# Step order of the fused attention and FFN pipeline reworked, with the v1 transposes of chunks 0 and 1 given another PSUM bank

A Trainium2 kernel in raw Bass, reviewed for correctness before it was run.

## The reference

~~~python
import numpy as np
import jax
import jax.numpy as jnp
def _softmax(x, axis=-1):
    return jax.nn.softmax(x, axis=axis)
def _gelu(x):
    return jax.nn.gelu(x, approximate=True)
def _silu(x):
    return jax.nn.silu(x)
def _sigmoid(x):
    return jax.nn.sigmoid(x)
def _layernorm(x, axis=-1, eps=1e-05):
    m = jnp.mean(x, axis=axis, keepdims=True)
    v = jnp.var(x, axis=axis, keepdims=True)
    return (x - m) / jnp.sqrt(v + eps)
def _scatter_add(tgt, idx, src, axis=0):
    return tgt.at[idx].add(src)
def _segment_sum(src, seg, n):
    return jax.ops.segment_sum(src, seg, n)
kernel_name = 'mk_seq_postln_d1_jaxref_r4_62a1d0'
def setup_inputs(seed: int=0):
    np.random.seed(seed)
    _w = jnp.asarray
    def _L0_attn_setup():
        import jax, jax.numpy as jnp
        import numpy as np
        import math
        B = 2
        D_MODEL = 512
        L_MAX = 1024
        FILTER_ORDER = 64
        EMB_DIM = 3
        SHORT_K = 3
        def _pos_emb(L):
            t = jnp.linspace(0.0, 1.0, L)[:, None]
            t_resc = jnp.linspace(0.0, L - 1.0, L)
            w = 2.0 * math.pi * t_resc / L
            bands = (EMB_DIM - 1) // 2
            f = jnp.linspace(0.0001, bands - 1.0, bands)
            ang = f[None, :] * w[:, None]
            z = jnp.concatenate([t, jnp.cos(ang), -jnp.sin(ang)], axis=-1)
            return (z, t)
        def _filter_k(L, w0, b0, freq, w1, b1, w2, b2, w3):
            z, t = _pos_emb(L)
            h = jnp.sin(freq * (z @ w0.T + b0))
            h = jnp.sin(freq * (h @ w1.T + b1))
            h = jnp.sin(freq * (h @ w2.T + b2))
            h = h @ w3.T
            max_decay = math.log(0.01) / 0.3
            min_decay = math.log(0.01) / 1.5
            deltas = jnp.linspace(min_decay, max_decay, h.shape[-1])
            decay = jnp.exp(-t * jnp.abs(deltas)[None, :])
            return (h * decay).T
        def _fftconv(u, k, bias):
            L = u.shape[-1]
            n = 2 * L
            k_f = jnp.fft.rfft(k, n=n) / n
            u_f = jnp.fft.rfft(u, n=n)
            y = jnp.fft.irfft(u_f * k_f, n=n, norm='forward')[..., :L]
            return y + u * bias[:, None]
        key = jax.random.key(seed)
        ks = jax.random.split(key, 16)
        D = D_MODEL
        def n(k, shape, scale=0.02):
            return jax.random.normal(k, shape, dtype=jnp.float32) * scale
        return {'x': jax.random.normal(ks[0], (B, L_MAX, D), dtype=jnp.float32), 'in_proj_w': n(ks[1], (3 * D, D)), 'in_proj_b': n(ks[2], (3 * D,)), 'short_w': n(ks[3], (3 * D, 1, SHORT_K), 0.3), 'short_b': n(ks[4], (3 * D,), 0.1), 'mlp_w0': n(ks[5], (FILTER_ORDER, EMB_DIM), 0.5), 'mlp_b0': n(ks[6], (FILTER_ORDER,), 0.5), 'sin_freq': jnp.ones((1, FILTER_ORDER), dtype=jnp.float32), 'mlp_w1': n(ks[7], (FILTER_ORDER, FILTER_ORDER), 0.1), 'mlp_b1': n(ks[8], (FILTER_ORDER,), 0.1), 'mlp_w2': n(ks[9], (FILTER_ORDER, FILTER_ORDER), 0.1), 'mlp_b2': n(ks[10], (FILTER_ORDER,), 0.1), 'mlp_w3': n(ks[11], (D, FILTER_ORDER), 0.1), 'filter_bias': jax.random.normal(ks[12], (D,), dtype=jnp.float32), 'out_proj_w': n(ks[13], (D, D)), 'out_proj_b': n(ks[14], (D,))}
    _L0_attn_in = _L0_attn_setup()
    def _L0_ffn_setup():
        import jax, jax.numpy as jnp
        import numpy as np
        DIM = 512
        HID = 1408
        ZERO_POINT = 128.0
        def _qlinear(x, wq, scale):
            W = (wq.astype(jnp.float32) - ZERO_POINT) * scale[:, None]
            return jnp.einsum('bsd,hd->bsh', x, W)
        key = jax.random.key(seed)
        ks = jax.random.split(key, 7)
        B, S = (4, 512)
        sg = jax.random.uniform(ks[1], (HID,)) * (0.02 / np.sqrt(DIM)) + 0.0001
        su = jax.random.uniform(ks[3], (HID,)) * (0.02 / np.sqrt(DIM)) + 0.0001
        sd = jax.random.uniform(ks[5], (DIM,)) * (0.02 / np.sqrt(HID)) + 0.0001
        return {'x': jax.random.normal(ks[0], (B, S, DIM), dtype=jnp.float32), 'wq_gate': jax.random.randint(ks[2], (HID, DIM), 0, 64, dtype=jnp.int32), 's_gate': sg, 'wq_up': jax.random.randint(ks[4], (HID, DIM), 0, 64, dtype=jnp.int32), 's_up': su, 'wq_down': jax.random.randint(ks[6], (DIM, HID), 0, 64, dtype=jnp.int32), 's_down': sd}
    _L0_ffn_in = _L0_ffn_setup()
    _d = {'L0_attn_x': _L0_attn_in['x'], 'L0_attn_in_proj_w': _L0_attn_in['in_proj_w'], 'L0_attn_in_proj_b': _L0_attn_in['in_proj_b'], 'L0_attn_short_w': _L0_attn_in['short_w'], 'L0_attn_short_b': _L0_attn_in['short_b'], 'L0_attn_mlp_w0': _L0_attn_in['mlp_w0'], 'L0_attn_mlp_b0': _L0_attn_in['mlp_b0'], 'L0_attn_sin_freq': _L0_attn_in['sin_freq'], 'L0_attn_mlp_w1': _L0_attn_in['mlp_w1'], 'L0_attn_mlp_b1': _L0_attn_in['mlp_b1'], 'L0_attn_mlp_w2': _L0_attn_in['mlp_w2'], 'L0_attn_mlp_b2': _L0_attn_in['mlp_b2'], 'L0_attn_mlp_w3': _L0_attn_in['mlp_w3'], 'L0_attn_filter_bias': _L0_attn_in['filter_bias'], 'L0_attn_out_proj_w': _L0_attn_in['out_proj_w'], 'L0_attn_out_proj_b': _L0_attn_in['out_proj_b'], 'L0_ffn_wq_gate': _L0_ffn_in['wq_gate'], 'L0_ffn_s_gate': _L0_ffn_in['s_gate'], 'L0_ffn_wq_up': _L0_ffn_in['wq_up'], 'L0_ffn_s_up': _L0_ffn_in['s_up'], 'L0_ffn_wq_down': _L0_ffn_in['wq_down'], 'L0_ffn_s_down': _L0_ffn_in['s_down']}
    _x0 = _d['L0_attn_x']
    _d['L0_attn_x'] = jax.random.normal(jax.random.fold_in(jax.random.key(seed), 1), (8, 512, 512), dtype=_x0.dtype)
    del _x0
    return _d
def reference(L0_attn_x, L0_attn_in_proj_w, L0_attn_in_proj_b, L0_attn_short_w, L0_attn_short_b, L0_attn_mlp_w0, L0_attn_mlp_b0, L0_attn_sin_freq, L0_attn_mlp_w1, L0_attn_mlp_b1, L0_attn_mlp_w2, L0_attn_mlp_b2, L0_attn_mlp_w3, L0_attn_filter_bias, L0_attn_out_proj_w, L0_attn_out_proj_b, L0_ffn_wq_gate, L0_ffn_s_gate, L0_ffn_wq_up, L0_ffn_s_up, L0_ffn_wq_down, L0_ffn_s_down):
    def _L0_attn_ref(x, in_proj_w, in_proj_b, short_w, short_b, mlp_w0, mlp_b0, sin_freq, mlp_w1, mlp_b1, mlp_w2, mlp_b2, mlp_w3, filter_bias, out_proj_w, out_proj_b):
        import jax, jax.numpy as jnp
        import numpy as np
        import math
        B = 2
        D_MODEL = 512
        L_MAX = 1024
        FILTER_ORDER = 64
        EMB_DIM = 3
        SHORT_K = 3
        def _pos_emb(L):
            t = jnp.linspace(0.0, 1.0, L)[:, None]
            t_resc = jnp.linspace(0.0, L - 1.0, L)
            w = 2.0 * math.pi * t_resc / L
            bands = (EMB_DIM - 1) // 2
            f = jnp.linspace(0.0001, bands - 1.0, bands)
            ang = f[None, :] * w[:, None]
            z = jnp.concatenate([t, jnp.cos(ang), -jnp.sin(ang)], axis=-1)
            return (z, t)
        def _filter_k(L, w0, b0, freq, w1, b1, w2, b2, w3):
            z, t = _pos_emb(L)
            h = jnp.sin(freq * (z @ w0.T + b0))
            h = jnp.sin(freq * (h @ w1.T + b1))
            h = jnp.sin(freq * (h @ w2.T + b2))
            h = h @ w3.T
            max_decay = math.log(0.01) / 0.3
            min_decay = math.log(0.01) / 1.5
            deltas = jnp.linspace(min_decay, max_decay, h.shape[-1])
            decay = jnp.exp(-t * jnp.abs(deltas)[None, :])
            return (h * decay).T
        def _fftconv(u, k, bias):
            L = u.shape[-1]
            n = 2 * L
            k_f = jnp.fft.rfft(k, n=n) / n
            u_f = jnp.fft.rfft(u, n=n)
            y = jnp.fft.irfft(u_f * k_f, n=n, norm='forward')[..., :L]
            return y + u * bias[:, None]
        Bn, L, D = x.shape
        u = x @ in_proj_w.T + in_proj_b
        u = jnp.transpose(u, (0, 2, 1))
        uc = jax.lax.conv_general_dilated(u, short_w, window_strides=(1,), padding=[(SHORT_K - 1, SHORT_K - 1)], feature_group_count=3 * D, dimension_numbers=('NCH', 'OIH', 'NCH'))
        uc = uc[..., :L] + short_b[None, :, None]
        x0, x1, v = jnp.split(uc, 3, axis=1)
        k = _filter_k(L, mlp_w0, mlp_b0, sin_freq, mlp_w1, mlp_b1, mlp_w2, mlp_b2, mlp_w3)
        v = v * x1
        v = _fftconv(v, k, filter_bias)
        y = v * x0
        y = jnp.transpose(y, (0, 2, 1))
        return y @ out_proj_w.T + out_proj_b
    def _L0_ffn_ref(x, wq_gate, s_gate, wq_up, s_up, wq_down, s_down):
        import jax, jax.numpy as jnp
        import numpy as np
        DIM = 512
        HID = 1408
        ZERO_POINT = 128.0
        def _qlinear(x, wq, scale):
            W = (wq.astype(jnp.float32) - ZERO_POINT) * scale[:, None]
            return jnp.einsum('bsd,hd->bsh', x, W)
        gate = _qlinear(x, wq_gate, s_gate)
        gate = jax.nn.silu(gate)
        up = _qlinear(x, wq_up, s_up)
        return _qlinear(gate * up, wq_down, s_down)
    x = L0_attn_x
    x = _layernorm(x + _L0_attn_ref(x, L0_attn_in_proj_w, L0_attn_in_proj_b, L0_attn_short_w, L0_attn_short_b, L0_attn_mlp_w0, L0_attn_mlp_b0, L0_attn_sin_freq, L0_attn_mlp_w1, L0_attn_mlp_b1, L0_attn_mlp_w2, L0_attn_mlp_b2, L0_attn_mlp_w3, L0_attn_filter_bias, L0_attn_out_proj_w, L0_attn_out_proj_b), axis=-1)
    x = _layernorm(x + _L0_ffn_ref(x, L0_ffn_wq_gate, L0_ffn_s_gate, L0_ffn_wq_up, L0_ffn_s_up, L0_ffn_wq_down, L0_ffn_s_down), axis=-1)
    return x
_drawn_inputs = setup_inputs
def setup_inputs(seed=0):
    import zlib
    import numpy as np
    out = dict(_drawn_inputs(seed))
    spreads = {'L0_attn_sin_freq': (1.0, 0.6)}
    factors = {'L0_attn_in_proj_b': 8.0,
     'L0_attn_mlp_w0': 2.982,
     'L0_attn_mlp_b1': 8.0,
     'L0_attn_mlp_b2': 8.0,
     'L0_attn_filter_bias': 6.667,
     'L0_attn_out_proj_b': 3.006,
     'L0_ffn_s_gate': 5.956,
     'L0_ffn_s_up': 6.626,
     'L0_ffn_s_down': 3.072}
    for name, (base, spread) in spreads.items():
        noise = np.random.default_rng([zlib.crc32(name.encode()), seed]).standard_normal(out[name].shape)
        drawn = base * np.exp(spread * noise) if base else spread * noise
        out[name] = jnp.asarray(drawn.astype(out[name].dtype))
    for name, factor in factors.items():
        out[name] = (out[name] * factor).astype(out[name].dtype)
    return out
~~~

## The kernel before

This version passed the check below.

Parts that the change does not touch are left out, as marked.

~~~python
from contextlib import ExitStack
import concourse.bass as bass
from concourse import mybir
P = 128
NSEQ, L, D = 8, 512, 512
HID = 1408
TB = L // P
CB = D // P
HB = HID // P
TAPS = 3
ORDER = 64
EPS = 1e-5
ZERO_POINT = 128.0
V, X1, X0 = 0, 1, 2
COLS = {V: 2, X1: 1, X0: 0}
MAGIC = 12582912.0
TWO_PI = 6.283185307179586
TWO_PI_HI = 6.28125
PI_BELOW = 3.1415925
F32 = mybir.dt.float32
F32R = mybir.dt.float32r
F16 = mybir.dt.float16
BF16 = mybir.dt.bfloat16
I32 = mybir.dt.int32
ALU = mybir.AluOpType
ACT = mybir.ActivationFunctionType
def plan(i, attn, prev, ffn, tail):
    steps = [("ip", 0, V), ("conv", 0, V), ("ip", 0, X1)] * attn
    steps += [("dn", -2, HB - 1)] * tail
    steps += [("conv", 0, X1), ("v1", 0)] * attn
    steps += [("tp", -1, 0), ("ptsplit", -1, 0)] * prev
    steps += [("ip", 0, X0), ("conv", 0, X0)] * attn
    steps += [("iv", -1, 0), ("tp", -1, 1), ("ptsplit", -1, 1), ("iv", -1, 1), ("z", -1), ("resid", -1)] * prev
    steps += [("tv", 0), ("vsplit", 0), ("fw", 0)] * attn
    steps += [("ln2", -2, 0), ("ln2", -2, 1), ("norm2", -2, 0), ("norm2", -2, 1)] * tail
    steps += [("prod", 0, 0), ("prod", 0, 1), ("prod", 0, 2)] * attn
    steps += [("op", -1, tb) for tb in range(TB)] * prev
    ln1 = [("ln1", -1, 0), ("ln1", -1, 1)] * prev
    norm1 = [("norm1", -1, 0), ("norm1", -1, 1)] * prev
    x2t = [step for tb in range(TB) for step in (("x2t", -1, tb), ("x2split", -1, tb))] * ffn
    if not attn:
        steps += ln1 + norm1 + x2t
        for j in range(HB if ffn else 0):
            steps += [("gu", -1, j)] + [("dn", -1, j - 1)] * (j > 0) + [("h", -1, j)]
        return steps
    steps += [("ip", 1, V), ("conv", 1, V), ("ip", 1, X1), ("conv", 1, X1), ("v1", 1), ("ip", 1, X0),
              ("tp", 0, 0), ("ptsplit", 0, 0)] + ln1[:1]
    steps += [("conv", 1, X0), ("iv", 0, 0)] + ln1[1:]
    steps += [("tp", 0, 1), ("ptsplit", 0, 1)] + norm1 + [("iv", 0, 1), ("z", 0), ("tv", 1), ("vsplit", 1), ("fw", 1)]
    steps += [("prod", 1, 0)] + x2t + [("prod", 1, 1)]
    steps += [("gu", -1, 0)] * ffn + [("prod", 1, 2)]
    steps += [("h", -1, 0), ("gu", -1, 1), ("dn", -1, 0), ("h", -1, 1)] * ffn
    def gate_up(j):
        return [("gu", -1, j)] * ffn
    def hidden(j):
        return [("h", -1, j)] * ffn
    def downs(j):
        return [("dn", -1, j)] * ffn
    for c, (a, b, k, e, f) in ((2, (2, 3, 4, None, 5)), (3, (6, 7, 8, 9, 10))):
        steps += [("ip", c, V), ("conv", c, V)] + downs(a - 1) + gate_up(a)
        steps += [("ip", c, X1)] + hidden(a) + [("conv", c, X1), ("v1", c), ("tp", c - 1, 0), ("ptsplit", c - 1, 0)]
        steps += downs(a) + [("ip", c, X0), ("conv", c, X0)] + gate_up(b) + [("iv", c - 1, 0)] + hidden(b)
        steps += [("tp", c - 1, 1), ("ptsplit", c - 1, 1)] + downs(b) + gate_up(k) + [("iv", c - 1, 1), ("z", c - 1)]
        if c == CB - 1 and i != NSEQ - 1:
            steps += [("xt", 0, 0), ("xsplit", 0, 0)] + hidden(k) + [("xt", 0, 1), ("xsplit", 0, 1)]
            steps += downs(k) + [("xt", 0, 2), ("xsplit", 0, 2), ("xt", 0, 3), ("xsplit", 0, 3)]
        else:
            steps += hidden(k)
            if c == CB - 1:
                steps += downs(k)
        if c == CB - 1:
            steps += gate_up(e) + [("tv", c), ("vsplit", c)] + hidden(e) + downs(e)
        else:
            steps += [("tv", c), ("vsplit", c)] + downs(k)
        steps += [("fw", c), ("prod", c, 0)] + gate_up(f) + [("prod", c, 1)] + hidden(f) + [("prod", c, 2)]
    return steps
PRODUCTS = [
    [(2, 2, 0), (2, 1, 1)],
    [(0, 2, 0), (0, 2, 1)],
    [(0, 2, 2), (0, 1, 3)],
]
FIRST_TO_TARGET = {(2, 2, 0), (0, 2, 0)}
STEPS_BEFORE = [[0, 2], [5, 7], [10, 13]]
SUMS_BEFORE = [[None, 0], [None, 1], [2, 3]]
PROD_STEPS, IM_SUMS = 16, 4
BANK_B_READ, BANK_A_READ = 4, 15
def build(nc, x, win, wout, wg, wu, wd, fwd, shifted, inv, decay, z_pos, w0, w1, w2, w3, net_cols, fbias,
          conv_w, conv_cols, gate_cols, up_cols, down_row, out_row, identity, out):
    ctx = ExitStack()
    with ctx:
        def sb(name, shape, dt):
            return ctx.enter_context(nc.sbuf_tensor(name, shape, dt))
        def sem(name):
            return ctx.enter_context(nc.semaphore(name))
# ... lines 95 to 112 left out
        xT_hi, xT_lo = (sb(f"xT_{n}", [P, CB, L], F32R) for n in ("hi", "lo"))
        cv = [sb("conv_v", [P, L], F32), sb("conv_x1", [P, L], F32)]
        cx0 = [sb(f"conv_x0_{n}", [P, L], F32) for n in range(2)]
        vT_hi, vT_lo = (sb(f"vT_{n}", [P, TB, P], F32R) for n in ("hi", "lo"))
        by_re = sb("by_re", [P, 2 * TB, P], F32)
        by_im = sb("by_im", [P, 2 * TB, P], F32)
        tmp = [sb(f"tmp_{n}", [P, 4, P], F32) for n in range(2)]
        pT_hi, pT_lo = (sb(f"pT_{n}", [P, 4, P], F32R) for n in ("hi", "lo"))
        z_hi, z_lo = (sb(f"z_{n}", [P, CB, L], F32R) for n in ("hi", "lo"))
        x2 = sb("x2", [P, TB, D], F32)
        x2T_hi, x2T_lo = (sb(f"x2T_{n}", [P, CB, L], F16) for n in ("hi", "lo"))
        hid = sb("hid", [P, L], F32)
        res_extra = sb("res_extra", [P, D], F32)
        residual = [x_tile[:, 0, :], x_tile[:, 1, :], hid[:, :], res_extra[:, :]]
        hid_hi, hid_lo = (sb(f"hid_{n}", [P, L], F32R) for n in ("hi", "lo"))
        stats = sb("stats", [P, 2, TB, 6], F32)
        mean_gap, mean_twice, square_sum, var_eps = (
            sb(n, [P, 2, TB], F32) for n in ("mean_gap", "mean_twice", "square_sum", "var_eps"))
        rstd = sb("rstd", [P, 2, TB], F32)
        shift = sb("shift", [P, 2, TB], F32)
        down = [ctx.enter_context(nc.psum_tensor(f"down{n}", [P, D], F32)) for n in range(TB)]
        gate_ps = ctx.enter_context(nc.psum_tensor("gate_ps", [P, L], F32))
        up_ps = ctx.enter_context(nc.psum_tensor("up_ps", [P, L], F32))
        bank = [ctx.enter_context(nc.psum_tensor(f"attn{n}", [P, 512], F32)) for n in range(2)]
        proj_bank = [{V: bank[0], X1: gate_ps, X0: up_ps}] * 2 + [{V: bank[0], X1: bank[1], X0: bank[1]}] * 2
        x2t_bank = [gate_ps, up_ps, gate_ps, up_ps]
        consts_in, taps_in, late_in = sem("consts_in"), sem("taps_in"), sem("late_in")
        decay_in = sem("decay_in")
        staged = [sem(f"staged{n}") for n in range(TB)]
        x_in = [sem(f"x_in{n}") for n in range(2)]
        res_in = [sem(f"res_in{n}") for n in range(TB)]
        stored = [sem(f"stored{n}") for n in range(TB)]
        stage_hi, stage_used, int_used = sem("stage_hi"), sem("stage_used"), sem("int_used")
        bias_step, half_set = sem("bias_step"), sem("half_set")
        net_mm, net_step, net_sin = sem("net_mm"), sem("net_step"), sem("net_sin")
        k_mm, k_done, filt_mm, filt_done = sem("k_mm"), sem("k_done"), sem("filt_mm"), sem("filt_done")
        xt_ready, ip_ready, tv_ready, fw_ready = sem("xt_ready"), sem("ip_ready"), sem("tv_ready"), sem("fw_ready")
        tp_ready, iv_ready, op_ready = sem("tp_ready"), sem("iv_ready"), sem("op_ready")
        xt_hi_done, xt_lo_done = sem("xt_hi_done"), sem("xt_lo_done")
        tap2_done, tap1_done, conv_done, v1_done = sem("tap2_done"), sem("tap1_done"), sem("conv_done"), sem("v1_done")
        vt_hi_done, vt_lo_done = sem("vt_hi_done"), sem("vt_lo_done")
        prod_step, im_sum = sem("prod_step"), sem("im_sum")
        spec_done = sem("spec_done")
        pt_hi_done, pt_lo_done = sem("pt_hi_done"), sem("pt_lo_done")
        z_done, z_hi_done, z_lo_done = sem("z_done"), sem("z_hi_done"), sem("z_lo_done")
        res_biased, ln2_scaled = sem("res_biased"), sem("ln2_scaled")
# ... lines 159 to 182 left out
        NFLOAT, NCODE = len(floats), len(codes)
# ... lines 184 to 193 left out
        def _(sp):
            def load_x(s, tb):
                n = s * TB + tb
                return sp.dma_start(x_tile[:, tb % 2, :], x[bass.ds(n * P, P), :] if not isinstance(n, int)
                                    else x[n * P:(n + 1) * P, :]).then_inc(x_in[tb % 2], 16)
            sp.dma_start(small_w[:, 1, :], w1).then_inc(consts_in, 16)
            sp.dma_start(small_w[:, 2, :], w2).then_inc(consts_in, 16)
# ... lines 201 to 231 left out
            def load_residuals(i):
                s = i - 1
                for tb in range(TB):
                    if tb < 2:
                        if tb == 0:
                            sp.wait_ge(xt_ready, TB * NSEQ if isinstance(i, int) and i == NSEQ else TB * (i + 1))
                            if isinstance(i, int) and i == NSEQ:
                                sp.wait_ge(ln_sum[0], TB * s)
# ... lines 240 to 258 left out
        def _(act):
            A = nc.scalar.activation
# ... lines 261 to 275 left out
            def split_stage(n):
                src, cols, hi, _ = floats[n]
                act.wait_ge(staged[n % TB], 16 * (n // TB) + 16)
                A(hi, x2[:, n % TB, :cols], ACT.Copy).then_inc(stage_hi, 1)
            def xsplit(s, tb):
                act.wait_ge(xt_ready, TB * s + tb + 1)
                src = bank[tb % 2][:, :].rearrange("p (c t) -> p c t", c=CB)
                A(xT_hi[:, :, tb * P:(tb + 1) * P], src, ACT.Copy).then_inc(xt_hi_done, 1)
            for n in range(2):
                split_stage(n)
# ... lines 286 to 297 left out
            for m in range(2 * CB):
                act.wait_ge(filt_mm, m + 1)
                c, pair = m // 2, m % 2
                A(filt[:, c, 2 * pair:2 * pair + 2, :, :].rearrange("p d r f -> p (d r f)"), bank[m % 2][:, :],
                  ACT.Copy).then_inc(filt_done, 1)
            def conv(n, c, t):
                q = COLS[t] * CB + c
                dst = cv[t] if t != X0 else cx0[c % 2]
                act.wait_ge(ip_ready, 3 * n + t + 1)
                if t == V and not isinstance(n, int) or t == V and n > 0:
                    act.wait_ge(tv_ready, n)
                if t == X1 and (not isinstance(n, int) or n > 0):
                    act.wait_ge(v1_done, n)
                if t == X0 and (not isinstance(n, int) or n > 1):
                    act.wait_ge(z_lo_done, n - 1)
                    act.wait_ge(z_hi_done, n - 1)
                for a, b in ((0, 1), (1, 2), (2, L)):
                    last = A(dst[:, a:b], proj_bank[c][t][:, a:b], ACT.Identity, scale=taps[:, q, 2:3],
                             bias=conv_bias[:, min(a, 2), q:q + 1])
                last.then_inc(tap2_done, 1)
            def run(i, steps):
                for kind, *at in steps:
                    if kind in ("conv", "vsplit", "ptsplit", "z"):
                        c = at[0]
                        n = CB * i + c
                    if kind == "conv":
                        conv(n, c, at[1])
                    elif kind == "vsplit":
                        act.wait_ge(tv_ready, n + 1)
                        if not isinstance(n, int) or n > 0:
                            act.wait_ge(fw_ready, 2 * n)
                        A(vT_hi[:, :, :].rearrange("p a b -> p (a b)"), bank[0][:, :], ACT.Copy).then_inc(vt_hi_done, 1)
                    elif kind == "ptsplit":
                        h = at[1]
                        act.wait_ge(tp_ready, 2 * n + h + 1)
                        if not isinstance(n, int) or 2 * n + h > 0:
                            act.wait_ge(iv_ready, 2 * n + h)
                        A(pT_hi[:, :, :].rearrange("p a b -> p (a b)"), bank[0][:, :], ACT.Copy).then_inc(pt_hi_done, 1)
                    elif kind == "z":
                        cc = c % CB
                        act.wait_ge(z_done, n + 1)
                        if not isinstance(n, int) or n >= CB:
                            act.wait_ge(op_ready, n - cc)
                        A(z_hi[:, cc, :], cx0[cc % 2][:, :], ACT.Copy).then_inc(z_hi_done, 1)
                    elif kind == "xsplit":
                        tb = at[1]
                        act.wait_ge(ip_ready, 3 * CB * (i + 1))
                        xsplit(i + 1, tb)
                    elif kind in ("norm1", "norm2"):
                        s, half, w = i + at[0], at[1], 0 if kind == "norm1" else 1
                        act.wait_ge(ln_shift[w], 2 * s + half + 1)
                        for tb in (2 * half, 2 * half + 1):
                            A(x2[:, tb, :], x2[:, tb, :], ACT.Identity, scale=rstd[:, w, tb:tb + 1],
                              bias=shift[:, w, tb:tb + 1]).then_inc(ln_done[w], 1)
                    elif kind == "x2split":
                        s, tb = i + at[0], at[1]
                        act.wait_ge(x2t_ready, TB * s + tb + 1)
                        src = x2t_bank[tb][:, :].rearrange("p (c t) -> p c t", c=CB)
                        A(x2T_hi[:, :, tb * P:(tb + 1) * P], src, ACT.Copy).then_inc(x2t_hi_done, 1)
                    elif kind == "h":
                        s, j = i + at[0], at[1]
# ... lines 359 to 362 left out
                        if j == 0:
                            act.wait_ge(ln_sum[0], TB * s + 3)
                        A(hid[:, :], gate_ps[:, :], ACT.Silu, scale=gate_scale[:, j:j + 1]).then_inc(silu_done, 1)
                        act.wait_ge(h_done, m + 1)
                        if not isinstance(m, int) or m > 0:
                            act.wait_ge(dn_done, m)
                        A(hid_hi[:, :], hid[:, :], ACT.Copy).then_inc(h_hi_done, 1)
            bodies(act, run)
        @block.gpsimd
        def _(pool):
            G = nc.gpsimd
# ... lines 374 to 381 left out
            def run(i, steps):
                converted = 0
                for kind, *at in steps:
# ... lines 385 to 389 left out
                    if kind == "v1":
                        pool.wait_ge(conv_done, 3 * n + 2)
                        G.tensor_tensor(cv[V][:, :], cv[V][:, :], cv[X1][:, :], ALU.mult).then_inc(v1_done, 1)
                    elif kind == "prod":
                        part = at[1]
# ... lines 395 to 434 left out
        def _(dve):
            Vv = nc.vector
            TT, STT, TS = Vv.tensor_tensor, Vv.scalar_tensor_tensor, Vv.tensor_scalar
            def split_stage(n):
                _, cols, hi, lo = floats[n]
                dve.wait_ge(stage_hi, n + 1)
                TT(lo, x2[:, n % TB, :cols], f32(hi), ALU.subtract).then_inc(stage_used, 1)
            def xsplit(s, tb):
                dve.wait_ge(xt_hi_done, TB * s + tb + 1)
                src = bank[tb % 2][:, :].rearrange("p (c t) -> p c t", c=CB)
                ts = slice(tb * P, (tb + 1) * P)
                TT(xT_lo[:, :, ts], src, f32(xT_hi[:, :, ts]), ALU.subtract).then_inc(xt_lo_done, 1)
            dve.wait_ge(taps_in, 80)
            STTb = [(0, 2, in_out_bias[:, 1, :]), (1, 1, conv_bias[:, 0, :]), (2, 0, conv_bias[:, 1, :])]
            done = 0
            for row, tap, base in STTb:
                TT(conv_bias[:, row, :], in_out_bias[:, 0, :], taps[:, :, tap], ALU.mult).then_inc(bias_step, 1)
                dve.wait_ge(bias_step, done + 1)
                TT(conv_bias[:, row, :], conv_bias[:, row, :], base, ALU.add).then_inc(bias_step, 1)
                dve.wait_ge(bias_step, done + 2)
                done += 2
# ... lines 456 to 481 left out
            for d in range(TB):
# ... lines 483 to 485 left out
                src = (by_re if d < 2 else by_im)[:, 4 * (d % 2):4 * (d % 2) + 4, :]
                TT(src, bank[d % 2][:, :].rearrange("p (a b) -> p a b", a=4), src, ALU.mult).then_inc(k_done, 1)
            dve.wait_ge(k_done, 1)
            TT(by_re[:1, :4, :], by_re[:1, :4, :], tmp[1][:1, :, :], ALU.add).then_inc(k_done, 1)
            for n in range(12, NFLOAT):
                split_stage(n)
            def products(n, c, part, seq, has_tail):
# ... lines 493 to 501 left out
                for k, (j, blocks, d) in enumerate(PRODUCTS[part]):
# ... lines 503 to 506 left out
                    if (j, blocks, d) in FIRST_TO_TARGET:
                        TT(by_re[:, rows, :], u, re_k, ALU.mult).then_inc(prod_step, 1)
                        TT(by_im[:, rows, :], u, im_k, ALU.mult).then_inc(prod_step, 1)
                    else:
                        dve.wait_ge(prod_step, base)
                        TT(tmp[0][:, :2 * blocks, :], u, re_k, ALU.mult).then_inc(prod_step, 1)
                        sums = IM_SUMS * n + SUMS_BEFORE[part][k]
                        if not (isinstance(sums, int) and sums == 0):
                            dve.wait_ge(im_sum, sums)
                        TT(tmp[1][:, :2 * blocks, :], u, im_k, ALU.mult).then_inc(prod_step, 1)
                        dve.wait_ge(prod_step, base + 1)
                        TT(by_re[:, rows, :], by_re[:, rows, :], tmp[0][:, :2 * blocks, :], ALU.add)\
                            .then_inc(prod_step, 1)
            def run(i, steps):
                for kind, *at in steps:
                    if kind in ("conv", "vsplit", "ptsplit", "z", "prod"):
                        c = at[0]
                        n = CB * i + c
                    if kind == "conv":
                        t = at[1]
                        q = COLS[t] * CB + c
                        dst, src = cv[t] if t != X0 else cx0[c % 2], proj_bank[c][t]
                        dve.wait_ge(tap2_done, 3 * n + t + 1)
                        STT(out=dst[:, 1:], in0=src[:, :L - 1], scalar=taps[:, q, 1:2], in1=dst[:, 1:],
                            op0=ALU.mult, op1=ALU.add).then_inc(tap1_done, 1)
                        dve.wait_ge(tap1_done, 3 * n + t + 1)
                        STT(out=dst[:, 2:], in0=src[:, :L - 2], scalar=taps[:, q, 0:1], in1=dst[:, 2:],
                            op0=ALU.mult, op1=ALU.add).then_inc(conv_done, 1)
                    elif kind == "vsplit":
                        dve.wait_ge(vt_hi_done, n + 1)
                        TT(vT_lo[:, :, :].rearrange("p a b -> p (a b)"), bank[0][:, :],
                           f32(vT_hi[:, :, :]).rearrange("p a b -> p (a b)"), ALU.subtract).then_inc(vt_lo_done, 1)
                    elif kind == "prod":
                        products(n, c, at[1], i, ("ln2", -2, 0) in steps)
                    elif kind == "ptsplit":
                        h = at[1]
                        dve.wait_ge(pt_hi_done, 2 * n + h + 1)
                        TT(pT_lo[:, :, :].rearrange("p a b -> p (a b)"), bank[0][:, :],
                           f32(pT_hi[:, :, :]).rearrange("p a b -> p (a b)"), ALU.subtract).then_inc(pt_lo_done, 1)
                    elif kind == "z":
                        dve.wait_ge(iv_ready, 2 * n + 2)
                        dve.wait_ge(conv_done, 3 * n + 3)
                        y = cx0[c % 2]
                        TT(y[:, :], bank[1][:, :], y[:, :], ALU.mult).then_inc(z_done, 1)
                    elif kind == "xsplit":
                        xsplit(i + 1, at[1])
                    elif kind == "ln1":
                        s, half = i + at[0], at[1]
                        for tb in (2 * half, 2 * half + 1):
                            dve.wait_ge(op_ready, TB * s + tb + 1)
                            dve.wait_ge(res_biased, TB * s + tb + 1)
                            if isinstance(s, int) and s == 0:
                                dve.wait_ge(int_used, NCODE)
                            else:
                                dve.wait_ge(stored[tb], 16 * s)
                            TT(x2[:, tb, :], down[tb][:, :], residual[tb], ALU.add).then_inc(ln_sum[0], 1)
                        moments(0, s, half)
                    elif kind == "ln2":
# ... lines 565 to 575 left out
                        for k, tb in enumerate((2 * half, 2 * half + 1)):
                            TT(ts[k], down[tb][:, :], down_scale[:, :], ALU.mult).then_inc(ln2_scaled, 1)
                        for k, tb in enumerate((2 * half, 2 * half + 1)):
                            dve.wait_ge(ln2_scaled, TB * s + tb + 1)
                            TT(x2[:, tb, :], x2[:, tb, :], ts[k], ALU.add).then_inc(ln_sum[1], 1)
                        moments(1, s, half)
                    elif kind in ("norm1", "norm2"):
# ... lines 583 to 587 left out
                    elif kind == "x2split":
# ... lines 589 to 591 left out
                        ts = slice(tb * P, (tb + 1) * P)
                        TT(x2T_lo[:, :, ts], src, x2T_hi[:, :, ts], ALU.subtract).then_inc(x2t_lo_done, 1)
                    elif kind == "h":
                        s, j = i + at[0], at[1]
# ... lines 596 to 600 left out
                        dve.wait_ge(h_hi_done, m + 1)
                        TT(hid_lo[:, :], hid[:, :], f32(hid_hi[:, :]), ALU.subtract).then_inc(h_lo_done, 1)
            def moments(w, s, half):
                tbs = (2 * half, 2 * half + 1)
# ... lines 605 to 610 left out
                dve.wait_ge(ln_stats[w], TB * s + 2 * half + 2)
                TT(mean_gap[:, w, hs], even[:, :, 1], odd[:, :, 1], ALU.subtract).then_inc(ln_part[w], 1)
                TT(mean_twice[:, w, hs], even[:, :, 1], odd[:, :, 1], ALU.add).then_inc(ln_part[w], 1)
                TT(square_sum[:, w, hs], even[:, :, 2], odd[:, :, 2], ALU.add).then_inc(ln_part[w], 1)
                dve.wait_ge(ln_part[w], done + 1)
                STT(out=mean_gap[:, w, hs], in0=mean_gap[:, w, hs], scalar=0.25, in1=mean_gap[:, w, hs],
# ... lines 617 to 619 left out
                dve.wait_ge(ln_part[w], done + 5)
                TT(var_eps[:, w, hs], square_sum[:, w, hs], mean_gap[:, w, hs], ALU.add).then_inc(ln_var[w], 1)
            bodies(dve, run)
        @block.tensor
        def _(pe):
# ... lines 625 to 632 left out
            def transpose_x(s, tb):
                pe.wait_ge(x_in[tb % 2], 16 * (2 * s + tb // 2) + 16)
                for c in range(CB):
                    last = nc.tensor.transpose(bank[tb % 2][:, c * P:(c + 1) * P], x_tile[:, tb % 2, c * P:(c + 1) * P],
                                               ident[:, :])
                last.then_inc(xt_ready, 1)
            pe.wait_ge(taps_in, 80)
            for tb in range(TB):
# ... lines 641 to 645 left out
            for layer in range(3):
                rhs = down_scale[:3, :] if layer == 0 else tmp[0][:ORDER, :, :].rearrange("p a b -> p (a b)")
                lhsT = small_w[:3, 0, :] if layer == 0 else small_w[:, layer, :]
                if layer:
                    pe.wait_ge(net_sin, layer)
                mm(bank[0][:ORDER, :], lhsT, rhs, start=True, stop=True).then_inc(net_mm, 1)
            pe.wait_ge(net_sin, 3)
            for d in range(TB):
                if d >= 2:
                    pe.wait_ge(k_done, d - 1)
                mm(bank[d % 2][:, :], tmp[0][:ORDER, d, :], out_bias[:ORDER, :], start=True, stop=True).then_inc(k_mm, 1)
            pe.wait_ge(k_done, TB + 1)
            pe.wait_ge(decay_in, 16 * (TB + 3))
            for m in range(2 * CB):
# ... lines 660 to 662 left out
                for d in (2 * pair, 2 * pair + 1):
# ... lines 664 to 667 left out
                    if d:
                        last = mm(dst, k_of(d - 1), hid[:, 2 * P:], start=False, stop=True)
                last.then_inc(filt_mm, 1)
            def run(i, steps):
                attn = any(s[0] == "ip" for s in steps)
                for kind, *at in steps:
                    if kind in ("ip", "tv", "fw", "tp", "iv"):
                        c = at[0]
                        n = CB * i + c
                        first = isinstance(n, int) and n == 0
                    if kind == "ip":
                        t = at[1]
                        if t == V and first:
                            pe.wait_ge(stage_used, 6)
                            pe.wait_ge(filt_done, 2 * CB)
                        elif t == V:
                            if c == 0:
                                pe.wait_ge(xt_lo_done, TB * (i + 1))
                            pe.wait_ge(prod_step, PROD_STEPS * (n - 1) + BANK_B_READ)
                        elif t == X1:
                            if first:
                                pe.wait_ge(stage_used, 10)
                            elif c >= 2:
                                pe.wait_ge(prod_step, PROD_STEPS * (n - 1) + BANK_A_READ)
                            elif c == 1:
                                pe.wait_ge(conv_done, 3 * n)
                            elif not (isinstance(i, int) and i == 1):
                                pe.wait_ge(h_done, HB * (i - 1))
                        else:
                            if first:
                                pe.wait_ge(stage_used, 14)
                            if c >= 2:
                                pe.wait_ge(conv_done, 3 * n + 2)
                        cs = slice(COLS[t] * D + c * P, COLS[t] * D + (c + 1) * P)
                        three(proj_bank[c][t][:, :], [(win_hi[:, kb, cs], win_lo[:, kb, cs], xT_hi[:, kb, :], xT_lo[:, kb, :])
                                                   for kb in range(CB)]).then_inc(ip_ready, 1)
                    elif kind == "tv":
                        pe.wait_ge(v1_done, n + 1)
                        if not first:
                            pe.wait_ge(pt_lo_done, 2 * n)
                        if c == CB - 1 and ("xt", 0, 2) in steps:
                            pe.wait_ge(xt_lo_done, TB * (i + 1) + 3)
                        for j in range(TB):
                            last = nc.tensor.transpose(bank[0][:, j * P:(j + 1) * P], cv[V][:, j * P:(j + 1) * P],
                                                       ident[:, :])
                        last.then_inc(tv_ready, 1)
                    elif kind == "fw":
                        pe.wait_ge(vt_lo_done, n + 1)
                        if not first:
                            pe.wait_ge(z_done, n)
                        else:
                            pe.wait_ge(conv_done, 3)
                        if c == CB - 1 and ("xt", 0, 3) in steps:
                            pe.wait_ge(xt_lo_done, TB * (i + 1) + 4)
                        for j in range(TB):
                            dst = bank[1 - j // 2][:, (j % 2) * 2 * P:(j % 2 + 1) * 2 * P]
                            last = three(dst, [(vT_hi[:, j, :], vT_lo[:, j, :], fwd_hi[:, :], fwd_lo[:, :])])
                            if j % 2:
                                last.then_inc(fw_ready, 1)
                    elif kind == "tp":
                        h = at[1]
                        if h == 0:
                            pe.wait_ge(spec_done, n + 1)
                            if attn:
                                pe.wait_ge(conv_done, 3 * (n + 1) + 1)
                            else:
                                pe.wait_ge(prod_step, PROD_STEPS * (n + 1))
                        else:
                            pe.wait_ge(pt_lo_done, 2 * n + 1)
                        for k in range(4):
                            last = nc.tensor.transpose(bank[0][:, k * P:(k + 1) * P], by_re[:, 4 * h + k, :], ident[:, :])
                        last.then_inc(tp_ready, 1)
                    elif kind == "iv":
                        h = at[1]
                        pe.wait_ge(pt_lo_done, 2 * n + h + 1)
                        if h == 0 and c >= 1:
                            pe.wait_ge(conv_done, 3 * (n + 1) + 3)
                        for ii in range(2):
                            dst = bank[1][:, (2 * h + ii) * P:(2 * h + ii + 1) * P]
                            last = three(dst, [(pT_hi[:, 2 * ii + r, :], pT_lo[:, 2 * ii + r, :], inv_hi[:, r, :],
                                                inv_lo[:, r, :]) for r in range(2)])
                        last.then_inc(iv_ready, 1)
                    elif kind == "xt":
                        tb = at[1]
                        if tb == 0:
                            pe.wait_ge(pt_lo_done, 2 * (CB * i + CB - 1))
                        elif tb == 1:
                            pe.wait_ge(z_done, CB * i + CB - 1)
                        else:
                            pe.wait_ge(xt_lo_done, TB * (i + 1) + tb - 1)
                        transpose_x(i + 1, tb)
                    elif kind == "op":
                        s, tb = i + at[0], at[1]
                        if tb == 0:
                            pe.wait_ge(z_lo_done, CB * (s + 1))
                            if isinstance(s, int) and s == 0:
                                pe.wait_ge(stage_used, NFLOAT)
                        if not (isinstance(s, int) and s == 0):
                            pe.wait_ge(ln2_scaled, TB * (s - 1) + tb + 1)
                        ts = slice(tb * P, (tb + 1) * P)
                        three(down[tb][:, :], [(z_hi[:, c, ts], z_lo[:, c, ts], wout_hi[:, c, :], wout_lo[:, c, :])
                                               for c in range(CB)]).then_inc(op_ready, 1)
                    elif kind == "x2t":
                        s, tb = i + at[0], at[1]
                        pe.wait_ge(ln_done[0], TB * s + tb + 1)
                        if tb >= 2:
                            pe.wait_ge(x2t_lo_done, TB * s + tb - 1)
                        elif attn:
                            pe.wait_ge(conv_done, 3 * (CB * i + 1) + 3)
                        else:
                            pe.wait_ge(h_done, HB * s)
                        for c in range(CB):
                            last = nc.tensor.transpose(x2t_bank[tb][:, c * P:(c + 1) * P], x2[:, tb, c * P:(c + 1) * P],
                                                       ident[:, :])
                        last.then_inc(x2t_ready, 1)
                    elif kind == "gu":
                        s, j = i + at[0], at[1]
                        m = HB * s + j
                        js = slice(j * P, (j + 1) * P)
                        if j == 0:
                            pe.wait_ge(x2t_lo_done, TB * (s + 1))
                            if isinstance(s, int) and s == 0:
                                pe.wait_ge(int_used, NCODE)
                        if j > 0:
                            pe.wait_ge(silu_done, m)
                        for k in range(CB):
                            mm(gate_ps[:, :], wg_sb[:, k, js], x2T_hi[:, k, :], start=k == 0, stop=False)
                            last = mm(gate_ps[:, :], wg_sb[:, k, js], x2T_lo[:, k, :], start=False, stop=k == CB - 1)
                        last.then_inc(gate_ready, 1)
                        if j > 0:
                            pe.wait_ge(h_done, m)
                        for k in range(CB):
                            mm(up_ps[:, :], wu_sb[:, k, js], x2T_hi[:, k, :], start=k == 0, stop=False)
                            last = mm(up_ps[:, :], wu_sb[:, k, js], x2T_lo[:, k, :], start=False, stop=k == CB - 1)
                        last.then_inc(up_ready, 1)
                    elif kind == "dn":
                        s, j = i + at[0], at[1]
# ... lines 805 to 808 left out
                        for tb in range(TB):
                            ts = slice(tb * P, (tb + 1) * P)
                            mm(down[tb][:, :], hid_hi[:, ts], wd_sb[:, j, :], start=j == 0, stop=False)
                            last = mm(down[tb][:, :], hid_lo[:, ts], wd_sb[:, j, :], start=False, stop=j == HB - 1)
                        last.then_inc(dn_done, 1)
            bodies(pe, run)
def shape_constants():
# ... lines 816 to 849 left out
ORDER_OF_ARGUMENTS = ["x", "win", "wout", "wg", "wu", "wd", "fwd", "shifted", "inv", "decay", "z_pos", "w0", "w1", "w2",
                      "w3", "net_cols", "fbias", "conv_w", "conv_cols", "gate_cols", "up_cols", "down_row", "out_row",
                      "identity"]
def kernel(**inputs):
# ... lines 854 to 858 left out
    args = [nc.dram_tensor(f"in_{n}", arrays[n].shape, _mybir.dt.from_np(arrays[n].dtype), kind="ExternalInput").ap()
            for n in ORDER_OF_ARGUMENTS]
    out = nc.dram_tensor("out", (NSEQ * L, D), _mybir.dt.float32, kind="ExternalOutput").ap()
# ... lines 862 to 865 left out
~~~

## The change

The change shortens waits around `bank[0]`. For chunks 0 and 1 the transposed gated value goes into `gate_ps` through `v1t_bank`, so `tv` and `vsplit` can run while the previous chunk's inverse transform still occupies the attention banks. The plan moves `tv`/`vsplit` ahead of the `iv` steps, runs both `ln1` halves and `norm1` earlier, and puts the hidden step `h` ahead of `z` in chunks 2 and 3. Waits on `vt_lo_done` and `pt_lo_done` are moved or added to match the new bank owners.

~~~diff
--- before.py
+++ after.py
@@ -27,12 +27,12 @@
 def plan(i, attn, prev, ffn, tail):
     steps = [("ip", 0, V), ("conv", 0, V), ("ip", 0, X1)] * attn
     steps += [("dn", -2, HB - 1)] * tail
     steps += [("conv", 0, X1), ("v1", 0)] * attn
-    steps += [("tp", -1, 0), ("ptsplit", -1, 0)] * prev
-    steps += [("ip", 0, X0), ("conv", 0, X0)] * attn
+    steps += [("ip", 0, X0)] * attn + [("tp", -1, 0), ("ptsplit", -1, 0)] * prev + [("conv", 0, X0)] * attn
+    steps += [("tv", 0), ("vsplit", 0)] * attn
     steps += [("iv", -1, 0), ("tp", -1, 1), ("ptsplit", -1, 1), ("iv", -1, 1), ("z", -1), ("resid", -1)] * prev
-    steps += [("tv", 0), ("vsplit", 0), ("fw", 0)] * attn
+    steps += [("fw", 0)] * attn
     steps += [("ln2", -2, 0), ("ln2", -2, 1), ("norm2", -2, 0), ("norm2", -2, 1)] * tail
     steps += [("prod", 0, 0), ("prod", 0, 1), ("prod", 0, 2)] * attn
     steps += [("op", -1, tb) for tb in range(TB)] * prev
     ln1 = [("ln1", -1, 0), ("ln1", -1, 1)] * prev
@@ -42,12 +42,11 @@
         steps += ln1 + norm1 + x2t
         for j in range(HB if ffn else 0):
             steps += [("gu", -1, j)] + [("dn", -1, j - 1)] * (j > 0) + [("h", -1, j)]
         return steps
-    steps += [("ip", 1, V), ("conv", 1, V), ("ip", 1, X1), ("conv", 1, X1), ("v1", 1), ("ip", 1, X0),
-              ("tp", 0, 0), ("ptsplit", 0, 0)] + ln1[:1]
-    steps += [("conv", 1, X0), ("iv", 0, 0)] + ln1[1:]
-    steps += [("tp", 0, 1), ("ptsplit", 0, 1)] + norm1 + [("iv", 0, 1), ("z", 0), ("tv", 1), ("vsplit", 1), ("fw", 1)]
+    steps += ln1 + [("ip", 1, V), ("conv", 1, V), ("ip", 1, X1), ("conv", 1, X1), ("v1", 1)] + norm1
+    steps += [("ip", 1, X0), ("tp", 0, 0), ("ptsplit", 0, 0), ("conv", 1, X0), ("tv", 1), ("vsplit", 1), ("iv", 0, 0)]
+    steps += [("tp", 0, 1), ("ptsplit", 0, 1), ("iv", 0, 1), ("z", 0), ("fw", 1)]
     steps += [("prod", 1, 0)] + x2t + [("prod", 1, 1)]
     steps += [("gu", -1, 0)] * ffn + [("prod", 1, 2)]
     steps += [("h", -1, 0), ("gu", -1, 1), ("dn", -1, 0), ("h", -1, 1)] * ffn
     def gate_up(j):
@@ -59,16 +58,15 @@
     for c, (a, b, k, e, f) in ((2, (2, 3, 4, None, 5)), (3, (6, 7, 8, 9, 10))):
         steps += [("ip", c, V), ("conv", c, V)] + downs(a - 1) + gate_up(a)
         steps += [("ip", c, X1)] + hidden(a) + [("conv", c, X1), ("v1", c), ("tp", c - 1, 0), ("ptsplit", c - 1, 0)]
         steps += downs(a) + [("ip", c, X0), ("conv", c, X0)] + gate_up(b) + [("iv", c - 1, 0)] + hidden(b)
-        steps += [("tp", c - 1, 1), ("ptsplit", c - 1, 1)] + downs(b) + gate_up(k) + [("iv", c - 1, 1), ("z", c - 1)]
+        steps += [("tp", c - 1, 1), ("ptsplit", c - 1, 1)] + downs(b) + gate_up(k) + [("iv", c - 1, 1)]
+        steps += hidden(k) + [("z", c - 1)]
         if c == CB - 1 and i != NSEQ - 1:
-            steps += [("xt", 0, 0), ("xsplit", 0, 0)] + hidden(k) + [("xt", 0, 1), ("xsplit", 0, 1)]
+            steps += [("xt", 0, 0), ("xsplit", 0, 0), ("xt", 0, 1), ("xsplit", 0, 1)]
             steps += downs(k) + [("xt", 0, 2), ("xsplit", 0, 2), ("xt", 0, 3), ("xsplit", 0, 3)]
-        else:
-            steps += hidden(k)
-            if c == CB - 1:
-                steps += downs(k)
+        elif c == CB - 1:
+            steps += downs(k)
         if c == CB - 1:
             steps += gate_up(e) + [("tv", c), ("vsplit", c)] + hidden(e) + downs(e)
         else:
             steps += [("tv", c), ("vsplit", c)] + downs(k)
@@ -134,8 +132,9 @@
         gate_ps = ctx.enter_context(nc.psum_tensor("gate_ps", [P, L], F32))
         up_ps = ctx.enter_context(nc.psum_tensor("up_ps", [P, L], F32))
         bank = [ctx.enter_context(nc.psum_tensor(f"attn{n}", [P, 512], F32)) for n in range(2)]
         proj_bank = [{V: bank[0], X1: gate_ps, X0: up_ps}] * 2 + [{V: bank[0], X1: bank[1], X0: bank[1]}] * 2
+        v1t_bank = [gate_ps, gate_ps, bank[0], bank[0]]
         x2t_bank = [gate_ps, up_ps, gate_ps, up_ps]
         consts_in, taps_in, late_in = sem("consts_in"), sem("taps_in"), sem("late_in")
         decay_in = sem("decay_in")
         staged = [sem(f"staged{n}") for n in range(TB)]
@@ -325,9 +324,9 @@
                     elif kind == "vsplit":
                         act.wait_ge(tv_ready, n + 1)
                         if not isinstance(n, int) or n > 0:
                             act.wait_ge(fw_ready, 2 * n)
-                        A(vT_hi[:, :, :].rearrange("p a b -> p (a b)"), bank[0][:, :], ACT.Copy).then_inc(vt_hi_done, 1)
+                        A(vT_hi[:, :, :].rearrange("p a b -> p (a b)"), v1t_bank[c][:, :], ACT.Copy).then_inc(vt_hi_done, 1)
                     elif kind == "ptsplit":
                         h = at[1]
                         act.wait_ge(tp_ready, 2 * n + h + 1)
                         if not isinstance(n, int) or 2 * n + h > 0:
@@ -533,9 +532,9 @@
                         STT(out=dst[:, 2:], in0=src[:, :L - 2], scalar=taps[:, q, 0:1], in1=dst[:, 2:],
                             op0=ALU.mult, op1=ALU.add).then_inc(conv_done, 1)
                     elif kind == "vsplit":
                         dve.wait_ge(vt_hi_done, n + 1)
-                        TT(vT_lo[:, :, :].rearrange("p a b -> p (a b)"), bank[0][:, :],
+                        TT(vT_lo[:, :, :].rearrange("p a b -> p (a b)"), v1t_bank[c][:, :],
                            f32(vT_hi[:, :, :]).rearrange("p a b -> p (a b)"), ALU.subtract).then_inc(vt_lo_done, 1)
                     elif kind == "prod":
                         products(n, c, at[1], i, ("ln2", -2, 0) in steps)
                     elif kind == "ptsplit":
@@ -690,8 +689,9 @@
                             elif c >= 2:
                                 pe.wait_ge(prod_step, PROD_STEPS * (n - 1) + BANK_A_READ)
                             elif c == 1:
                                 pe.wait_ge(conv_done, 3 * n)
+                                pe.wait_ge(vt_lo_done, n)
                             elif not (isinstance(i, int) and i == 1):
                                 pe.wait_ge(h_done, HB * (i - 1))
                         else:
                             if first:
@@ -702,20 +702,21 @@
                         three(proj_bank[c][t][:, :], [(win_hi[:, kb, cs], win_lo[:, kb, cs], xT_hi[:, kb, :], xT_lo[:, kb, :])
                                                    for kb in range(CB)]).then_inc(ip_ready, 1)
                     elif kind == "tv":
                         pe.wait_ge(v1_done, n + 1)
-                        if not first:
+                        if c >= 2:
                             pe.wait_ge(pt_lo_done, 2 * n)
                         if c == CB - 1 and ("xt", 0, 2) in steps:
                             pe.wait_ge(xt_lo_done, TB * (i + 1) + 3)
                         for j in range(TB):
-                            last = nc.tensor.transpose(bank[0][:, j * P:(j + 1) * P], cv[V][:, j * P:(j + 1) * P],
+                            last = nc.tensor.transpose(v1t_bank[c][:, j * P:(j + 1) * P], cv[V][:, j * P:(j + 1) * P],
                                                        ident[:, :])
                         last.then_inc(tv_ready, 1)
                     elif kind == "fw":
                         pe.wait_ge(vt_lo_done, n + 1)
                         if not first:
                             pe.wait_ge(z_done, n)
+                            pe.wait_ge(pt_lo_done, 2 * n)
                         else:
                             pe.wait_ge(conv_done, 3)
                         if c == CB - 1 and ("xt", 0, 3) in steps:
                             pe.wait_ge(xt_lo_done, TB * (i + 1) + 4)
@@ -773,8 +774,9 @@
                         if tb >= 2:
                             pe.wait_ge(x2t_lo_done, TB * s + tb - 1)
                         elif attn:
                             pe.wait_ge(conv_done, 3 * (CB * i + 1) + 3)
+                            pe.wait_ge(vt_lo_done, CB * i + 2)
                         else:
                             pe.wait_ge(h_done, HB * s)
                         for c in range(CB):
                             last = nc.tensor.transpose(x2t_bank[tb][:, c * P:(c + 1) * P], x2[:, tb, c * P:(c + 1) * P],
~~~

## The check

The check is the build for the chip, then a run in the instruction-level simulator with its race detector on. The run must end, and the outputs must be finite and agree with the reference within bounds. The ways it can end:

A. it passes
B. a data race: two accesses to the same memory (SBUF, PSUM or DRAM) that nothing orders, a PSUM bank conflict among them
C. a semaphore race: a wait that different increments can meet, or an increment or clear that is not ordered with a wait and can change what the wait sees
D. deadlock or hang: instructions wait on each other for ever, whether the build finds the cycle, the simulator stops, or the run times out
E. NaN or inf turns up in an output or on the way
F. wrong values: finite, but they differ from the reference by more than the check allows
G. a read of memory that was never written or still holds another tile's data, or an access out of bounds
H. the build refuses the kernel: no space, an operand or instruction that the hardware rules do not allow, or a check of the builder such as low-precision accumulation
I. the chip stops the program with an error

## The review, before the run

The riskiest resource is `gate_ps`, which now has one more user in each of chunks 0 and 1. Write n = 4i + c.

**`gate_ps`, chunk 0.**
- `ip 0 X1` writes it after `h_done >= HB*(i-1)`, which covers the last hidden step of the earlier sequence.
- `conv 0 X1` reads it on ACT, then on DVE. `tv 0` overwrites it after `v1_done >= n+1`, and Pool's `v1` itself waits `conv_done >= 3n+2`. Both readers are therefore finished.
- `vsplit 0` reads on ACT, then on DVE behind `vt_hi_done`, so the two engines do not share the bank at once.

**`gate_ps`, chunk 1.**
- `ip 1 X1` has the new `pe.wait_ge(vt_lo_done, n)`, which is 4i+1, exactly `vsplit 0`.
- `tv 1` is guarded by `v1_done` again.
- `x2t` for tb 0 and 1 waits `conv_done` and `vt_lo_done >= CB*i+2`, which is `vsplit 1`.

**i = 1 has no `h_done` wait on `ip 0 X1`.** In iteration 0 the last user of `gate_ps` is now `tv 1`. PE has already passed `fw 1`, which waits `vt_lo_done >= 2`, so program order closes this. `up_ps` is closed by `iv 1 0`, which waits `conv_done >= 9`.

**`bank[0]`.**
- `tv` dropped `pt_lo_done >= 2n` for c < 2 and no longer writes there.
- `fw` blocks j = 2, 3 do write it. `fw` now waits `pt_lo_done >= 2n`, so `ptsplit` of chunk n-1, half 1, is done.
- At n = 0 the previous reader is `conv 0 V`, covered by `conv_done >= 3`.
- For c = 2, 3 the old wait remains; at c = 2 the value 8i+4 is exactly `ptsplit 1 1`.
- `tp 0 0` waits `conv_done >= 3(n+1)+1`, which is `conv 1 V`.
- `ip 1 V` waits `prod_step >= 16*4i+4`, past the four reads of the B bank.

**`bank[1]`.**
- `fw` waits `z_done >= n`.
- `iv` for c = -1 and 0 follows `tp`, which waits `spec_done` and a later `conv_done`. The products have read the bank by then.

**`up_ps`.** `ip 0 X0` moved ahead of `tp -1 0`. It is covered by the wait in `ip 0 X1`. `ip 1 X0` is covered by `conv_done >= 3n` in `ip 1 X1`.

**SBUF reuse.**
- `vT_hi` is rewritten after `fw_ready >= 2n`; `vT_lo` follows through `vt_hi_done`.
- `cv[V]` is rewritten after `tv_ready >= n`.
- `cx0` is rewritten after `z_hi_done` and `z_lo_done >= n-1`, the chunk two back.
- `pT` still waits `iv_ready`.
- The earlier `ln1` still waits `op_ready`, `res_biased` and `stored[tb]` before writing `x2`. Its two halves use disjoint `hs` slices, as the back-to-back `ln2` halves already did.

**Deadlock.**
- PE in chunk 0: `ip X0`, `tp -1 0`, `tv 0`, `iv`, `tp`, `iv`, `fw`.
- ACT and DVE: `conv X1`, `ptsplit`, `conv X0`, `vsplit`, `ptsplit`, `z`. Every wait points to earlier work.
- `ln1` before `ip 1 V` needs the `op` steps, the residual loads and the stores, none of which needs chunk 1.
- With `h 8` before `z 2`: `h 8` needs `gu 8` and `dn 7`, both issued earlier on PE. `xt 0 1` waits `z_done` and `dn 8` waits `h`; neither blocks the other.

**Counts.** Each plan keeps the same multiset of steps. `hidden(k)` appears once on every branch, and `downs(k)` still appears once in chunk 3, including the last sequence. Each per-kind semaphore order is kept: conv V, X1, X0; tp 0, 1; z in chunk order.

**Numerics and operands.** The transposes write a [P, 512] fp32 bank of the same shape. No accumulation group is open in `gate_ps` when `tv` writes it. Arithmetic is unchanged.

**Least trusted place.** Pool's integer conversions are left out. DVE's `ln1` at s = 0 waits `int_used >= NCODE`, and `ln1` now precedes `v1 1`. If conversions ran on past chunk 0 of iteration 1, DVE and Pool would block each other. `converted = 0` at the start of each `run` suggests they all finish in iteration 0. The hidden SP loop is another unseen part, but the dependencies it serves are the same.

Chances: A 90%, B 4%, C 1%, D 3%, E 0.3%, F 1%, G 0.3%, H 0.3%, I 0.1%.

Forecast: A.

## The result

The version passed the check.

## Which parts matter

Each of these was run through the same check:

- the change without its part at lines 537 to 694 (from `TT(vT_lo[:, :, :].rearrange("p a b -> p (a b)"), bank[0][:, :],`) of the kernel before: failed with a data race ("PsumBankConflict: PSUM bank conflict (core 0): DVE READ(attn0) and the earlier PE WRITE(attn0) both use PSUM bank 6, partitions 0-31, and nothing orders them: the earlier instruction is PE instruction #163 and engine DVE is only synchronized with PE instructions through #147. Two engines may not access one 2048-byte PSUM bank within the same 32-partition quadrant at the same time, reads included and whether or not their bytes overlap (here partitions 0-127 on PE and 0-127 on DVE): the bank is one single-ported RAM per partition and the hardware does not ")
- the change without its part at lines 718 to 777 (from `else:`) of the kernel before: passed the check

## Why

The change passed. What holds it up is mostly the order of steps on PE, and less the waits it adds.

**The split must read the bank the transpose wrote.** `tv` now writes `v1t_bank[c]`, which is `gate_ps` for c = 0 and 1. The ACT copy and the DVE subtract both name `v1t_bank[c][:, :]`. DVE starts after `dve.wait_ge(vt_hi_done, n + 1)`, so it follows the ACT copy, which itself follows `tv_ready`.

One run took away the DVE source together with `pe.wait_ge(vt_lo_done, n)` in `ip 1 X1`. It failed with a PSUM bank conflict: `DVE READ(attn0)` against `PE WRITE(attn0)`. `attn0` is `bank[0]`. After `tv`, PE goes on to `iv` half 0 and then `tp` half 1, which writes `bank[0]` and waits only for `pt_lo_done >= 2n+1` of the chunk being inverted, never for `vsplit`.

DVE was synchronized with PE through #147, and the write was #163. If `three` issues three products per pair, `iv` is 12 instructions and `tp` is 4, which makes the 16 between them. The distance alone is the same in chunk 0 (with `prev`) and chunk 1. But chunk 0 with `prev` comes only after trip 0, whose twelve `ip` steps would then be 144 instructions and whose `tv` and `fw` steps 64 more, so #163 points to `tp 0 1` in trip 0. `three` and `bodies` are left out, so this fits but does not prove it.

**`gate_ps` across chunks.** In chunk 0, `tv` overwrites what `conv X1` read. Pool's `v1` waits `conv_done >= 3n+2` and PE waits `v1_done`, so both readers are done. `ip 1 X1` then overwrites what `vsplit 0` read. Its new wait asks for 4i+1. `fw 0`, earlier on PE, already executed `pe.wait_ge(vt_lo_done, n + 1)` with n = 4i, the same value. By the code the new wait is redundant. It was never removed alone, and the printed conflict is on `attn0`, so no run settles that.

**`x2t` and `fw`.** The run without the part from line 718 lost `pe.wait_ge(pt_lo_done, 2 * n)` in `fw` and `pe.wait_ge(vt_lo_done, CB * i + 2)` in `x2t`, and still passed. The code shows why:
- `iv` half 1 of chunk n-1 comes before `fw` n on PE. Its own wait, `2 * n + h + 1` at n-1 and h = 1, is 2n.
- `fw 1` comes before `x2t` and waits `vt_lo_done >= 4i+2`.

Both added waits repeat what PE has already observed.

**The wait dropped from `tv`.** `tv 0` now stands before `tp -1 1` on PE. With the old `if not first`, PE at `tv 0` would wait for `pt_lo_done >= 8i`. The increment that reaches 8i is `ptsplit -1 1` on DVE, which needs `tp -1 1`, later in PE's own order. PE would wait for ever. Chunk 1 has the same shape: 8i+2 needs `tp 0 1`. `if c >= 2` avoids this. This slip was not run.

**`gate_ps` at i = 1.** `ip 0 X1` has no `h_done` wait there. The last PE write to it in trip 0 is `tv 1`, and `fw 1` on PE waited for `vsplit 1`, so PE order closes it.

**Not settled.** The lines of `products`, the Pool conversions, the residual loads and `bodies` are left out, so their part rests on the pass alone. Whether the new order is faster is not shown. Each added wait's need, taken singly, was not run.

## On a chip

No chip run is shown. The PSUM page of the Trainium skill says hardware neither arbitrates nor stalls when two engines meet in one bank and quadrant: the run ends with an error status and colliding reads return wrong data. Freedom from that on a chip rests here on the semaphore order traced in the code and on the simulator's race detector.

## The review in hindsight

The forecast was right. The step that decided it was following `gate_ps` owner by owner through both chunks, then `bank[0]` under `fw`, with each wait turned into a number. The i = 1 case was well found: "PE has already passed `fw 1`, which waits `vt_lo_done >= 2`, so program order closes this."

No step of the review was shown wrong. What it lacks is this same reasoning at the other places. The review says "`fw` now waits `pt_lo_done >= 2n`, so `ptsplit` of chunk n-1, half 1, is done", and it rests `x2t` on its new wait. The run without both waits passed. `iv` half 1 and `fw 1`, earlier on PE, already wait for exactly those values. The new wait in `ip 1 X1` is also credited, though `fw 0` carries the same one.

The review also records that `tv` dropped its wait for c < 2 without saying that keeping it would have deadlocked PE. That was the stronger reason for the condition.

## What to carry to other kernels

When a step moves to another PSUM bank, check that its writer and every reader on every engine name the new bank. Here, putting one reader's old source back, along with removing one wait, raised a bank conflict with a PE write that nothing ordered with that read. For each wait that a change adds, look for an earlier wait on the same engine and the same semaphore, in every trip, for the same or a higher count: two of the waits added here could be removed together and the check still passed.
